# A change to a kernel

A Trainium2 kernel in raw Bass. Each change is traced through the code before it is run; then its result is given, and at the end why.

## The inputs

From the reference program:

~~~python
kernel_name = 'mk_decoder_postln_d2_seqx_r8_daa6f8'
~~~

The reference program's inputs, by name, type and shape:

~~~text
x: float32 [64, 64, 128]
ctx_1024: float32 [64, 64, 128]
mask_BxS2_bk0: bool [64, 64]
L0_attn_Wq: float32 [128, 128]
L0_attn_bq: float32 [128]
L0_attn_Wk: float32 [128, 128]
L0_attn_bk: float32 [128]
L0_attn_Wv: float32 [128, 128]
L0_attn_bv: float32 [128]
L0_attn_Wo: float32 [128, 128]
L0_attn_bo: float32 [128]
L0_attn_rel_bias: float32 [16, 257]
L0_xattn_Wq: float32 [128, 128]
L0_xattn_Wk: float32 [128, 128]
L0_xattn_Wv: float32 [128, 128]
L0_xattn_Wo: float32 [128, 128]
L0_ffn_Ws1: float32 [128, 64]
L0_ffn_Ws2: float32 [64, 128]
L0_ffn_W1: float32 [8, 128, 64]
L0_ffn_W2: float32 [8, 64, 128]
L0_ffn_Wr: float32 [128, 8]
L1_attn_proj_mat: float32 [8, 128]
L1_attn_Wq: float32 [128, 128]
L1_attn_bq: float32 [128]
L1_attn_Wk: float32 [128, 128]
L1_attn_bk: float32 [128]
L1_attn_Wv: float32 [128, 128]
L1_attn_bv: float32 [128]
L1_attn_Wo: float32 [128, 128]
L1_attn_bo: float32 [128]
L1_xattn_g1: float32 [128]
L1_xattn_b1: float32 [128]
L1_xattn_g2: float32 [128]
L1_xattn_b2: float32 [128]
L1_xattn_Wq: float32 [128, 1024]
L1_xattn_Wkv: float32 [128, 2048]
L1_xattn_Wout: float32 [1024, 128]
L1_ffn_norm1_w: float32 [128]
L1_ffn_w1: float32 [512, 128]
L1_ffn_act_scale: float32 [1]
L1_ffn_act_bias: float32 [1]
L1_ffn_norm2_w: float32 [512]
L1_ffn_w2: float32 [128, 512]
~~~

## The kernel

This version passes the check below. Parts that the changes do not touch are left out, as marked.

~~~python
from contextlib import ExitStack
import numpy as np
import concourse.bass as bass
from concourse import mybir
F32 = mybir.dt.float32
BF16 = mybir.dt.bfloat16
I32 = mybir.dt.int32
ALU = mybir.AluOpType
ACT = mybir.ActivationFunctionType
AX = mybir.AxisListType
P = 128
S = 64
B = 64
H = 16
DH = 8
NT = B * S // P
# ... lines 17 to 32 left out
def columns(widths):
    at, where = 0, {}
    for name, width in widths.items():
        where[name] = (at, at + width)
        at += width
    return where, at
# ... lines 39 to 44 left out
class Chain:
    def __init__(self, eng, sem, i, per):
        self.eng, self.sem, self.at, self.n = eng, sem, Count(i, per), 0
    def __call__(self, ins):
        self.n += 1
        ins.then_inc(self.sem, 1)
        self.eng.wait_ge(self.sem, self.at(self.n))
class Norm:
    def __init__(self, sb):
        self.sums, self.stats, self.moments = sb("sums", [P, T, P]), sb("stats", [P, T, 6]), sb("mom", [P, T, 2])
def residual_group(nc, c, norm, step, i, branch, x):
    step(nc.vector.tensor_tensor(norm.sums[:, :, :], branch, x, ALU.add))
    for t in range(T):
        last = nc.vector.bn_stats(norm.stats[:, t, :], norm.sums[:, t, :])
    step(last)
    nc.vector.tensor_scalar(c["stream"][:, bass.ds(i * T, T), :], norm.sums[:, :, :], 1.0, None, ALU.mult)
    for t in range(T):
        last = nc.vector.bn_aggr(norm.moments[:, t, :], norm.stats[:, t, :])
# ... lines 63 to 66 left out
def self_and_cross_attention_phase(nc, ctx, c, name):
    sb = lambda n, shape, dt=F32: ctx.enter_context(nc.sbuf_tensor(n, shape, dt))
    sem = lambda n: c["sem"](n)
    w, k = c["w"], c["const"]
    stream, moments, rstd, ps = c["stream"], c["moments"], c["rstd"], c["psum"]
# ... lines 72 to 93 left out
    a = {n: sem("a_" + n) for n in (shared + "scores softened based").split()}
    s = {n: sem("c_" + n) for n in (shared + "ctx_in0 ctx_in1 ctx_in2 staged ctx_stats ctx_measured cT_sb roped q16 qx rough").split()}
    variances, roots, inverses = sem("ac_variances"), sem("ac_roots"), sem("ac_inverses")
    with nc.Block() as block:
        @block.sync
        def _(sp):
            c["load_rest"](sp)
            for d in range(D):
                if d >= CTX_RING:
                    sp.wait_ge(s["xT_ps"], d - CTX_RING + 1)
                    sp.wait_ge(s["ctx_stats"], d - CTX_RING + 1)
                sp.dma_start(cs[:, d % CTX_RING, :, :], c["ctx"][:, 2 * d:2 * d + 2, :]).then_inc(s[f"ctx_in{d % CTX_RING}"], 16)
        @block.tensor
        def _(pe):
# ... lines 108 to 128 left out
            def a_scores(n):
# ... lines 130 to 134 left out
                for b in range(2):
                    for half in range(2):
                        rows = slice(half * S, half * S + S)
                        last = nc.tensor.matmul(ps[b * S:(b + 1) * S, half, :], a_QT[rows, d % 2, t * P + b * S:t * P + (b + 1) * S],
# ... lines 139 to 184 left out
            def rough(n):
# ... lines 186 to 192 left out
                for b in range(2):
                    for half in range(2):
                        rows = slice(half * S, half * S + S)
                        last = nc.tensor.matmul(ps[b * S:(b + 1) * S, half, :], QT16[rows, d % DUOS, t * P + b * S:t * P + (b + 1) * S],
                                                KX[rows, n % 2, b, :, :], start=True, stop=True)
                last.then_inc(s["rough"], 1)
            def scores(n):
# ... lines 200 to 206 left out
                for b in range(2):
                    for e in range(2):
                        for half in range(2):
                            rows = slice(half * S, half * S + S)
                            out = ps[e * S:e * S + S, TURNED + half, :].rearrange("p (j b q) -> p b j q", b=2, q=S)[:, b, :, :]
# ... lines 212 to 303 left out
        def _(act):
# ... lines 305 to 310 left out
            def a_project_in(d):
# ... lines 312 to 315 left out
                nc.scalar.activation(a_KT[:, d % 2, :], ps[:, IN2, 0:W], ACT.Identity, bias=w("a_bk")).then_inc(a["proj_sb"], 1)
                nc.scalar.activation(a_QT[:, d % 2, :], ps[:, IN2, W:2 * W], ACT.Identity, bias=c["bq_scaled"][:, :],
# ... lines 318 to 339 left out
            def exponent(n, s, of, scale):
# ... lines 341 to 344 left out
                nc.scalar.activation(of["probT"][:, n % 2, :, :], turned, ACT.Exp, scale=scale).then_inc(s["pT_sb"], 1)
# ... lines 346 to 393 left out
        def _(dve):
            def a_values(d):
# ... lines 396 to 398 left out
                for par in range(2):
# ... lines 400 to 402 left out
                    last = nc.vector.tensor_tensor(A["V2"][rows, d % V_RING, :, :, par * DH:(par + 1) * DH], src,
                                                   bv.unsqueeze(1).to_broadcast([S, BD, PAIRS, DH]), ALU.add)
                last.then_inc(a["v_sb"], 1)
            def a_soften(n):
# ... lines 407 to 411 left out
                nc.vector.tensor_tensor(a_prob[:, n % 2, :, :], ps[:, 0:2, :].rearrange("p a (h q) -> p (a h) q", q=S),
                                        c["relbias"][:, :, :], ALU.add).then_inc(a["softened"], 1)
                dve.wait_ge(a["softened"], n + 1)
                nc.vector.tensor_reduce(A["top"][:, n % 2, :], a_prob[:, n % 2, :, :], AX.X, ALU.max, negate=True).then_inc(a["tops"], 1)
# ... lines 416 to 450 left out
            def row_tops(n):
# ... lines 452 to 454 left out
                nc.vector.tensor_reduce(C["top"][:, n % 2, :], ps[:, 0:2, :].rearrange("p a (h q) -> p (a h) q", q=S), AX.X, ALU.max, negate=True
# ... lines 456 to 468 left out
            def residual(d, s, ready):
# ... lines 470 to 473 left out
                nc.vector.tensor_tensor(x, ps[:, OUT, 0:W].rearrange("p (t d) -> p t d", d=P), x, ALU.add).then_inc(s["out_read"], 1)
# ... lines 475 to 491 left out
            def variance(tiles, s):
                dve.wait_ge(s["measured"], tiles.stop)
                nc.vector.tensor_scalar(rstd[:, tiles], moments[:, tiles, 1], LN_EPS, None, ALU.add).then_inc(variances, 1)
# ... lines 495 to 580 left out
        def _(pool):
# ... lines 582 to 590 left out
            def with_bias(d):
                pool.wait_ge(a["xT_ps"], d + 1)
                nc.gpsimd.tensor_tensor(stream[:, 2 * d:2 * d + 2, :], stream[:, 2 * d:2 * d + 2, :],
                                        w("a_bo").unsqueeze(1).to_broadcast([P, 2, P]), ALU.add).then_inc(a["based"], 1)
            def queries_and_keys(d):
# ... lines 596 to 602 left out
                nc.gpsimd.tensor_tensor(QT[:, d % DUOS, :], ropes[:, 0, :], ropes[:, 1, :], ALU.add).then_inc(s["proj_sb"], 1)
                nc.gpsimd.tensor_tensor(KT[:, d % DUOS, :], ropes[:, 2, :], ropes[:, 3, :], ALU.add).then_inc(s["proj_sb"], 1)
# ... lines 605 to 621 left out
def experts_and_fourier_phase(nc, ctx, c, name):
    sb = lambda n, shape, dt=F32: ctx.enter_context(nc.sbuf_tensor(f"{name}_{n}", shape, dt))
    s = {n: c["sem"](f"{name}_{n}") for n in (
        "consts lifted staged based xT_ps xT_sb k_ps k_sb v_ps v_sb q_ps q_sb z_ps reduced rounded wrapped feats kv_ps kv_sb kvT_ps kvT_sb o_ps o_sb "
        "y_ps kept steps out_read mats_in ab_ps ab_sb mask_in ctx_in var root scales var2 root2 masked latents latent_steps0 latent_steps1").split()}
    e = {n: c["sem"](f"e_{n}") for n in (
        "staged xT_ps xT_sb logits_ps logits_read gap expgap router_steps barred up relued hidden lowered out_read measured "
        "variances roots inverses").split()}
    w, ps = c["w"], c["psum"]
# ... lines 631 to 670 left out
    logits, best, chosen = (room[:, at:at + T * E].rearrange("p (t e) -> p t e", e=E) for at in (3072, 3104, 3136))
# ... lines 672 to 695 left out
    with nc.Block() as block:
        @block.sync
        def _(sp):
            sp.dma_start(mats, c["l_mats"]).then_inc(s["mats_in"], 16)
            sp.dma_start(c["l_mask"][:, :], c["mask"]).then_inc(s["mask_in"], 16)
            sp.wait_ge(s["q_ps"], G)
            sp.dma_start(craw, c["ctx"][:, 0:2, :]).then_inc(s["ctx_in"], 16)
        @block.tensor
        def _(pe):
# ... lines 705 to 814 left out
            def latent_products(r):
# ... lines 816 to 821 left out
                for h in range(8 * (r % 2), 8 * (r % 2) + 8):
                    par = h % 2
                    rows = slice(par * S, par * S + S)
                    at = (h % 8 // 2) * P
                    last = nc.tensor.matmul(ps[:, 6 + par, at:at + P], mats[rows, of, h // 2, :], mats[rows, of + 1, h // 2, :],
# ... lines 827 to 855 left out
            def combine(g):
# ... lines 857 to 859 left out
                for t in range(T):
                    for q in range(Q4):
                        for half in range(2):
                            at = ((t % 2 * 2 + half) * Q4 + q) * P
                            toks = slice(t * P + half * S, t * P + half * S + S)
                            last = nc.tensor.matmul(ps[half * S:half * S + S, 6, t * P:(t + 1) * P], oT[:, q, toks], w("f_wo")[:, at:at + P],
# ... lines 866 to 918 left out
        def _(act):
# ... lines 920 to 928 left out
            def exponent(g):
                act.wait_ge(e["gap"], g + 1)
                nc.scalar.activation(gap, gap, ACT.Exp).then_inc(e["expgap"], 1)
# ... lines 932 to 945 left out
            def features(N):
# ... lines 947 to 967 left out
                nc.scalar.activation(cos, view(wrap[:, N % RING, :]), ACT.Sin, bias=half_pi[:, :], scale=-TWO_PI).then_inc(s["feats"], 1)
            def lift(N):
                act.wait_ge(s["z_ps"], N + 1)
                nc.scalar.activation(lifted[:, lifts_before(N) % 2, :], angles_at(N), ACT.Copy, bias=MAGIC).then_inc(s["lifted"], 1)
# ... lines 972 to 1044 left out
        def _(dve):
# ... lines 1046 to 1061 left out
            def bars(g):
                dve.wait_ge(e["expgap"], g + 1)
                nc.vector.tensor_scalar(gap, gap, 1.0, None, ALU.add).then_inc(e["router_steps"], 1)
# ... lines 1065 to 1074 left out
            def e_residual(g):
# ... lines 1076 to 1078 left out
                nc.vector.tensor_tensor(x, ps[:, OUT + g % 2, :].rearrange("p (t d) -> p t d", d=P), x, ALU.add).then_inc(e["out_read"], 1)
# ... lines 1080 to 1089 left out
            def variance(tiles):
                nc.vector.tensor_scalar(rstd[:, tiles], moments[:, tiles, 1], LN_EPS, None, ALU.add).then_inc(e["variances"], 1)
# ... lines 1092 to 1099 left out
            def keys(g):
                dve.wait_ge(s["k_ps"], g + 1)
                nc.vector.tensor_scalar(kT[:, :], ps[:, k_bank(g), :], turn_scale, kb[:, :], ALU.mult, ALU.add).then_inc(s["k_sb"], 1)
            def values(g):
                dve.wait_ge(s["v_ps"], g + 1)
                for n in range(4):
                    odd, b = divmod(n, 2)
                    half = slice(b * S, (b + 1) * S)
                    v = ps[half, x_bank(g), :].rearrange("p (a o h d) -> p o a h d", o=2, h=H, d=DH)[:, odd, :, :, :]
                    last = nc.vector.scalar_tensor_tensor(
                        vS[half, odd, :, :, n * DH:(n + 1) * DH], v, 1.0 / M,
                        vb[half, :].rearrange("p (h d) -> p h d", d=DH).unsqueeze(1).to_broadcast([S, T // 2, H, DH]), ALU.mult, ALU.add)
                last.then_inc(s["v_sb"], 1)
            def queries(g):
                dve.wait_ge(s["q_ps"], g + 1)
                nc.vector.tensor_scalar(qT[:, :], ps[:, k_bank(g), :], turn_scale, qb[:, :], ALU.mult, ALU.add).then_inc(s["q_sb"], 1)
            def reduce_(N):
# ... lines 1117 to 1120 left out
                else:
                    dve.wait_ge(s["z_ps"], N + 1)
                    nc.vector.tensor_scalar(whole[:, :], z, MAGIC, MAGIC, ALU.add, ALU.subtract).then_inc(s["rounded"], 1)
# ... lines 1124 to 1134 left out
            def residual(g):
# ... lines 1136 to 1138 left out
                nc.vector.tensor_tensor(x, ps[:, 6, :].rearrange("p (t d) -> p t d", d=P), x, ALU.add).then_inc(s["out_read"], 1)
# ... lines 1140 to 1142 left out
                last.then_inc(s["steps"], 1)
                dve.wait_ge(s["steps"], g + 1)
# ... lines 1145 to 1147 left out
            def variances():
                dve.wait_ge(s["mask_in"], 16)
                nc.vector.tensor_scalar(keep[:, :], c["l_mask"][:, 0:NT], 1.0, None, ALU.mult)
                nc.vector.tensor_scalar(drop[:, :], c["l_mask"][:, 0:NT], -1.0, 1.0, ALU.mult, ALU.add).then_inc(s["masked"], 1)
                dve.wait_ge(s["kept"], G - 1)
                nc.vector.tensor_scalar(c["rstd"][:, 0:MEASURED], c["moments"][:, 0:MEASURED, 1], LN_EPS, None, ALU.add)
                nc.vector.tensor_scalar(rstdc[:, :], c["ctx_moments"][:, :, 1], LN_EPS, None, ALU.add).then_inc(s["var"], 1)
            def scales():
# ... lines 1156 to 1164 left out
                nc.vector.tensor_scalar(rstd2[:, 0:MEASURED], rstd2[:, 0:MEASURED], LN_EPS, None, ALU.add).then_inc(s["var2"], 1)
# ... lines 1166 to 1174 left out
            def first_latents():
# ... lines 1176 to 1182 left out
                nc.vector.tensor_tensor(lat[:, :, :], gx[:, 0, :, :], wide(w("l_b2")), ALU.add).then_inc(s["latent_steps0"], 1)
# ... lines 1184 to 1231 left out
                            values(g + 1)
                        if n == KEYS + 7:
                            queries(g + 1)
                if g >= 1 and n == 4:
                    residual(g - 1)
        @block.gpsimd
        def _(pool):
            nc.gpsimd.tensor_tensor(projX[:, :, :], w("f_proj").unsqueeze(1).to_broadcast([P, H, M]),
                                    c["const"]("headmask").unsqueeze(2).to_broadcast([P, H, M]), ALU.mult).then_inc(s["consts"], 1)
            for g in range(G):
                if g >= 1:
                    pool.wait_ge(s["xT_ps"], g)
                    pool.wait_ge(s["based"], g)
                if (g + 1) * T > LATE.start:
                    pool.wait_ge(e["inverses"], 3)
                if g >= 1:
                    for t in range(T):
                        tile = g * T + t
                        last = nc.gpsimd.tensor_scalar(xs[:, t, :], c["stream"][:, tile, :], c["moments"][:, tile, 0:1],
                                                       c["rstd"][:, tile:tile + 1], ALU.subtract, ALU.mult)
                    last.then_inc(s["staged"], 1)
                pool.wait_ge(s["staged"], g + 1)
                nc.gpsimd.tensor_tensor(c["stream"][:, g * T:(g + 1) * T, :], xs[:, :, :],
                                        w("f_bo").unsqueeze(1).to_broadcast([P, T, P]), ALU.add).then_inc(s["based"], 1)
            pool.wait_ge(s["latents"], 1)
            nc.gpsimd.tensor_tensor(gx[:, 1, :, :], cx[:, :, :], wide(w("l_g1")), ALU.mult).then_inc(s["latent_steps1"], 1)
            pool.wait_ge(s["latent_steps1"], 1)
            nc.gpsimd.tensor_tensor(cx[:, :, :], gx[:, 1, :, :], wide(w("l_b1")), ALU.add).then_inc(s["latent_steps1"], 1)
            pool.wait_ge(s["latent_steps1"], 2)
            pool.wait_ge(s["masked"], 1)
            nc.gpsimd.tensor_tensor(gx[:, 1, :, :], cx[:, :, :], first_two(keep), ALU.mult).then_inc(s["latent_steps1"], 1)
            pool.wait_ge(s["latent_steps1"], 3)
            pool.wait_ge(s["latent_steps0"], 4)
            nc.gpsimd.tensor_tensor(cx[:, :, :], gx[:, 0, :, :], gx[:, 1, :, :], ALU.add)
def latents_bitlinear_phase(nc, ctx, c, name, out):
    sb = lambda n, shape, dt=F32: ctx.enter_context(nc.sbuf_tensor(f"{name}_{n}", shape, dt))
    s = {n: c["sem"](f"{name}_{n}") for n in (
# ... lines 1269 to 1275 stand in the diff
    out = out.rearrange("(n k) s d -> (k s) n d", k=2)
    QB = 4
    Q = B // QB
    TQ = 2
    HID = 512
    HC = HID // P
    MAGIC = 1.5 * 2.0 ** 23
    EPS_NORM, EPS_Q = 1e-8, 1e-5
    rstd2, rstdc, keep, drop, bias = c["l_rstd2"], c["l_rstdc"], c["l_keep"], c["l_drop"], sb("bias", [P, B])
    LATE = slice((G - 1) * T, NT)
    A, N = c["l_A"], c["l_N"]
    mask = c["l_mask"]
    mags, wscale = sb("mags", [P, 2]), sb("wscale", [P, 2])
    ones32 = sb("ones32", [P, P])
    wq, wmean, eps = sb("wq", [P, 2, HID], BF16), sb("wmean", [P, 2]), sb("eps", [P, 1])
    raw = [w("b_w1"), w("b_w2")]
    craw, lat, cx = sb("craw", [P, 2, TQ, P]), c["l_lat"], c["l_cx"]
    gx = sb("gx", [P, 2, TQ, P])
    XT, XT16 = sb("XT", [P, 3, QB, 2, S]), sb("XT16", [P, 3, QB, 2, S], BF16)
# ... lines 1295 to 1301 stand in the diff
    yT = sb("yT", [P, TQ * P])
    stats, mom1, mom3 = sb("stats", [P, TQ, 6]), sb("mom1", [P, TQ, 2]), sb("mom3", [P, TQ, 2])
    roots = sb("roots", [P, 2, TQ])
    xn, xi, xiT = sb("xn", [P, TQ, P]), sb("xi", [P, TQ, P], BF16), sb("xiT", [P, TQ * P], BF16)
    amax, xscale, deq = sb("amax", [P, TQ]), sb("xscale", [P, TQ]), sb("deq", [P, TQ])
    r, hh, hn = sb("r", [P, TQ, HID]), sb("hh", [P, TQ, HID]), sb("hn", [P, TQ, HID])
    ss2, amax2, hscale, deq2 = sb("ss2", [P, TQ]), sb("amax2", [P, TQ]), sb("hscale", [P, TQ]), sb("deq2", [P, TQ])
    hi, hiT = sb("hi", [P, TQ, HID], BF16), sb("hiT", [P, TQ, HID], BF16)
    z3, std3, normed = sb("z3", [P, TQ, P]), sb("std3", [P, TQ]), sb("normed", [P, 2, TQ, P])
    FIRST, LAST = -9, B + 26
    RO, SC, GA, SU, YB = 0, 2, 4, 6, 7
    def job(step, first):
        n, rest = divmod(step - first, QB)
        return n if rest == 0 and 0 <= n < Q else None
    def chunk(step, first):
        n, k = divmod(step - first, QB)
        return (n, k) if 0 <= n < Q else (None, None)
    def heads_at(q, k):
        return GA if q == 0 and k % 2 == 1 else RO
    with nc.Block() as block:
        @block.sync
        def _(sp):
            def context_in(q):
                if q >= 3:
                    sp.wait_ge(s["scaled"], q - 1)
                sp.dma_start(craw[:, q % 2, :, :], c["ctx"][:, TQ * q:TQ * q + TQ, :]).then_inc(s[f"ctx_in{q % 2}"], 16)
            def spread(p):
                sp.wait_ge(s["recip"], p + 1)
                if p >= 2:
# ... lines 1331 to 1338 stand in the diff
            context_in(1)
            context_in(2)
            for i in range(FIRST, LAST):
                if i % 2 == 0 and 0 <= i - 2 < B:
                    spread((i - 2) // 2)
                if job(i, -16) is not None and job(i, -16) >= 3:
                    context_in(job(i, -16))
                if job(i, 26) is not None:
                    store(job(i, 26))
            for n in range(2):
                sp.wait_ge(s[f"stored{n}"], 16 * Q // 2)
        @block.tensor
        def _(pe):
            def banks_free(i):
                if job(i - 1, -6) is not None:
                    pe.wait_ge(s["XT_sb"], job(i - 1, -6) + 1)
                if job(i - 1, 0) is not None:
                    pe.wait_ge(s["X_sb"], job(i - 1, 0) + 1)
                if job(i - 1, 10) is not None:
                    pe.wait_ge(s["out_read"], job(i - 1, 10) + 1)
                if job(i - 1, 15) is not None:
                    pe.wait_ge(s["r_sb"], TQ * (job(i - 1, 15) + 1))
                if job(i - 1, 21) is not None:
                    pe.wait_ge(s["hiT_sb"], TQ * (job(i - 1, 21) + 1))
            def scores(b):
                q, k = divmod(b, QB)
                if b >= 1:
                    pe.wait_ge(s["exped"], b)
                pe.wait_ge(s["th_sb"], QB * (q + 1))
                for n in range(2):
                    nc.tensor.matmul(ps[:, SC + n, :], XT[:, q % 3, k, :, :], th[:, q % 2, k, 8 * n:8 * n + 8, :], start=True, stop=False)
            def shift(b):
                pe.wait_ge(s["top"], b + 1)
                for j in range(PAIRS):
                    last = nc.tensor.matmul(ps[:, SC + j // 4, (j % 4) * P:(j % 4 + 1) * P],
                                            top[:, b % 4, j:j + 1].to_broadcast([P, P]), ident16[:, :], start=False, stop=(j % 4 == 3))
                last.then_inc(s["scores"], 1)
            def heads(q, k):
                at = heads_at(q, k)
                if q >= 1:
                    pe.wait_ge(s["th_sb"], QB * q + k)
                elif k >= 2:
                    pe.wait_ge(s["th_sb"], k - 1)
                pe.wait_ge(s["XT_sb"], q + 1)
                for j in range(QB):
                    last = nc.tensor.matmul(ps[:, at + j // 2, (j % 2) * 256:(j % 2 + 1) * 256], A[:, QB * k + j, :], XT[:, q % 3, :, 1, :],
                                            start=True, stop=True)
                last.then_inc(s["th_ps"], 1)
            def gather(b):
                q, k = divmod(b, QB)
                pe.wait_ge(s["X_sb"], q + 1)
                pe.wait_ge(s["exped"], b + 1)
# ... lines 1391 to 1406 stand in the diff
                    pe.wait_ge(s["staged"], q)
                for t in range(TQ):
                    nc.tensor.transpose(ps[:, SC + 1, t * P:(t + 1) * P], lat[:, t, :], ident)
                for t in range(TQ):
                    last = nc.tensor.transpose(ps[:, SC + 1, 256 + t * P:256 + (t + 1) * P], cx[:, t, :], ident)
                last.then_inc(s["latT_ps"], 1)
            def keys_back(q):
                pe.wait_ge(s["XT_sb"], q + 1)
                for b in range(QB):
                    last = nc.tensor.transpose(ps[:, SC, b * P:(b + 1) * P], XT[:, q % 3, b, :, :], ident)
                last.then_inc(s["X_ps"], 1)
            def combine(q, k):
                if q == 0 and k == 0:
                    pe.wait_ge(s["wsteps"], 1)
                if k == 0:
                    pe.wait_ge(s["px_sb"], QB * q + QB)
                    if q >= 1:
                        pe.wait_ge(s["yT_sb"], q)
                for h in range(QB * k, QB * k + QB):
                    last = nc.tensor.matmul(ps[:, YB, 0:256], N[:, h, :], px[:, q % 2, h, :, :], start=(h == 0), stop=(h == H - 1))
                if k == QB - 1:
                    last.then_inc(s["y_ps"], 1)
            def turn_back(q):
                pe.wait_ge(s["yT_sb"], q + 1)
                for t in range(TQ):
                    last = nc.tensor.transpose(ps[:, SC, t * P:(t + 1) * P], yT[:, t * P:(t + 1) * P], ident)
                last.then_inc(s["yt_ps"], 1)
            def rough(b):
                q, k = divmod(b, QB)
                pe.wait_ge(s["th_sb"], QB * (q + 1))
                pe.wait_ge(s["XT16"], q + 1)
                for j in range(PAIRS):
                    last = nc.tensor.matmul(ps[:, RO + j // 4, (j % 4) * P:(j % 4 + 1) * P], th16[:, q % 2, k, 2 * j:2 * j + 2, :],
                                            XT16[:, q % 3, k, :, :], start=True, stop=True)
                last.then_inc(s["rough"], 1)
            def tokens_turned(q):
                pe.wait_ge(s["x_ready"], q + 1)
                for t in range(TQ):
                    last = nc.tensor.matmul(ps[:, SU, t * P:(t + 1) * P], xi[:, t, :], ident16[:, :], start=True, stop=True)
                last.then_inc(s["x_ps"], 1)
            def hidden(q):
# ... lines 1448 to 1450 left out
                for t in range(TQ):
                    nc.tensor.matmul(ps[:, SC + t, :], xiT[:, t * P:(t + 1) * P], wq[:, 0, :], start=True, stop=True).then_inc(s["h_ps"], 1)
            def hidden_turned(q):
                pe.wait_ge(s["q_ready"], q + 1)
                for t in range(TQ):
                    for n in range(HC):
                        last = nc.tensor.matmul(ps[:, SC + t, n * P:(n + 1) * P], hi[:, t, n * P:(n + 1) * P], ident16[:, :],
                                                start=True, stop=True)
                    last.then_inc(s["q_ps"], 1)
            def down(q):
                pe.wait_ge(s["hiT_sb"], TQ * (q + 1))
                for t in range(TQ):
                    for n in range(HC):
                        last = nc.tensor.matmul(ps[:, SU, t * P:(t + 1) * P], hiT[:, t, n * P:(n + 1) * P], wq[:, 1, n * P:(n + 1) * P],
                                                start=(n == 0), stop=(n == HC - 1))
                last.then_inc(s["d_ps"], 1)
            for i in range(FIRST, LAST):
                if i == -6:
                    pe.wait_ge(s["mags"], 1)
                    nc.tensor.matmul(ps[:, YB, 0:2], ones32[:, :], mags[:, :], start=True, stop=True).then_inc(s["mag_ps"], 1)
                banks_free(i)
                if 0 <= i < B:
# ... lines 1473 to 1477 left out
                if job(i, 13) is not None:
                    pairs = min(max(0, (i - 2) // 2 + 1), B // 2)
                    pe.wait_ge(s["sums_read"], pairs)
                    tokens_turned(job(i, 13))
                if 0 <= i - 2 < B:
                    gather(i - 2)
                if i % 2 == 1 and 0 <= i < B:
                    if job(i, 13) is not None:
                        pe.wait_ge(s["xiT_sb"], job(i, 13) + 1)
                    if job(i - 1, 22) is not None:
                        pe.wait_ge(s["d_read"], job(i - 1, 22) + 1)
                    sums((i - 1) // 2)
                if 0 <= i < B:
                    pe.wait_ge(s["exped"], i + 1)
                if job(i, -6) is not None:
                    columns_in(job(i, -6))
                if job(i, 0) is not None:
                    keys_back(job(i, 0))
                if job(i, 10) is not None:
                    turn_back(job(i, 10))
                if job(i, 15) is not None:
                    hidden(job(i, 15))
                if job(i, 21) is not None:
                    hidden_turned(job(i, 21))
                if job(i, 22) is not None:
                    pe.wait_ge(s["sums_read"], min(i // 2, B // 2))
                    if job(i - 1, 13) is not None or job(i - 9, 13) is not None:
                        pe.wait_ge(s["xiT_sb"], min(Q, (i - 13) // QB + 1))
                    down(job(i, 22))
                q, k = chunk(i, 6)
                if q is not None:
                    combine(q, k)
                if 0 <= i + 1 < B:
                    q, k = chunk(i, -5)
                    if q is not None:
                        pe.wait_ge(s["th_sb"], QB * q + k + 1)
                    rough(i + 1)
        @block.scalar
        def _(act):
            def exponent(b):
# ... lines 1518 to 1527 stand in the diff
                nc.scalar.copy(th[:, q % 2, :, QB * k:QB * k + QB, :].rearrange("p b h s -> p h b s"),
                               ps[:, at:at + 2, :].rearrange("p a (h b s) -> p (a h) b s", h=2, b=QB))
                if q >= 2:
                    act.wait_ge(s["rough"], QB * (q - 1))
                nc.scalar.copy(th16[:, q % 2, :, QB * k:QB * k + QB, :].rearrange("p b h s -> p h b s"),
                               ps[:, at:at + 2, :].rearrange("p a (h b s) -> p (a h) b s", h=2, b=QB)).then_inc(s["th_sb"], 1)
            def keep_columns(q):
                act.wait_ge(s["latT_ps"], q + 1)
                nc.scalar.copy(XT[:, q % 3, :, 1, :], ps[:, SC + 1, 0:256].rearrange("p (b s) -> p b s", s=S))
                nc.scalar.copy(XT[:, q % 3, :, 0, :], ps[:, SC + 1, 256:512].rearrange("p (b s) -> p b s", s=S)).then_inc(s["XT_sb"], 1)
                act.wait_ge(s["XT_sb"], q + 1)
                nc.scalar.copy(XT16[:, q % 3, :, :, :], XT[:, q % 3, :, :, :]).then_inc(s["XT16"], 1)
            def keep_keys(q):
                act.wait_ge(s["X_ps"], q + 1)
                nc.scalar.copy(X[:, q % 2, :, :], ps[:, SC, :].rearrange("p (b d) -> p b d", d=P)).then_inc(s["X_sb"], 1)
            def keep_y(q):
                act.wait_ge(s["y_ps"], q + 1)
                if q >= 1:
                    act.wait_ge(s["yt_ps"], q)
                nc.scalar.copy(yT[:, :], ps[:, YB, 0:256]).then_inc(s["yT_sb"], 1)
            def tokens_turned(q):
                act.wait_ge(s["x_ps"], q + 1)
                nc.scalar.copy(xiT[:, :], ps[:, SU, 0:256]).then_inc(s["xiT_sb"], 1)
            def activate(q):
                act.wait_ge(s["deq1"], q + 1)
                if q == 0:
                    act.wait_ge(s["wsteps"], 5)
                if q >= 1:
                    act.wait_ge(s["ss2"], q)
                for t in range(TQ):
                    act.wait_ge(s["h_ps"], TQ * q + t + 1)
                    nc.scalar.activation(r[:, t, :], ps[:, SC + t, :], ACT.Relu, scale=deq[:, t:t + 1]).then_inc(s["r_sb"], 1)
                act.wait_ge(s["r_sb"], TQ * q + TQ)
                nc.scalar.activation(r[:, :, :], r[:, :, :], ACT.Square).then_inc(s["squared"], 1)
            def measure(q):
                act.wait_ge(s["hh"], q + 1)
                for t in range(TQ):
                    last = nc.scalar.activation(r[:, t, :], hh[:, t, :], ACT.Square, accum_out=ss2[:, t:t + 1])
                last.then_inc(s["ss2"], 1)
            def roots_of(q1, q2, q3):
# ... lines 1568 to 1570 left out
                if q2 is not None:
                    act.wait_ge(s["ss2"], q2 + 1)
                    nc.scalar.activation(ss2[:, :], ss2[:, :], ACT.Sqrt, bias=eps[:, :], scale=1.0 / HID).then_inc(s["root2b"], 1)
                if q3 is not None:
                    act.wait_ge(s["var3"], q3 + 1)
                    nc.scalar.activation(std3[:, :], std3[:, :], ACT.Sqrt).then_inc(s["root3"], 1)
            def hidden_turned(q):
                for t in range(TQ):
                    act.wait_ge(s["q_ps"], TQ * q + t + 1)
                    nc.scalar.copy(hiT[:, t, :], ps[:, SC + t, :]).then_inc(s["hiT_sb"], 1)
# ... lines 1581 to 1584 left out
            for i in range(FIRST, LAST):
                if 0 <= i < B:
# ... lines 1587 to 1607 left out
        def _(dve):
            count = [0]
            def step(ins):
                count[0] += 1
                ins.then_inc(s["steps"], 1)
                dve.wait_ge(s["steps"], count[0])
# ... lines 1614 to 1628 left out
            def row_tops(b):
# ... lines 1630 to 1632 left out
                nc.vector.tensor_reduce(top[:, b % 4, :], ps[:, RO:RO + 2, :].rearrange("p a (j n) -> p (a j) n", n=P), AX.X, ALU.max,
                                        negate=True).then_inc(s["top"], 1)
            def invert(p):
                dve.wait_ge(s["sums"], p + 1)
                if p >= 2:
                    for n in range(2):
                        dve.wait_ge(s[f"share{n}{p % 2}"], 128 * (p // 2))
                nc.vector.transpose(turned[:, :], ps[:, SU, :]).then_inc(s["sums_read"], 1)
                dve.wait_ge(s["sums_read"], p + 1)
                step(nc.vector.reciprocal(small[:, :], turned[:, :].rearrange("p (j n) -> p j n", n=32)[:, :, 0]))
                nc.vector.transpose(recip[:, p % 2, :], small[:, :].unsqueeze(2).to_broadcast([P, 16, 32])).then_inc(s["recip"], 1)
            def divide(b):
                q, k = divmod(b, QB)
                dve.wait_ge(s["px_ps"], b + 1)
                dve.wait_ge(s[f"share{b % 2}{b // 2 % 2}"], 128 * (b // 4 + 1))
                if k == 0 and q >= 2:
                    dve.wait_ge(s["y_ps"], q - 1)
                nc.vector.tensor_tensor(px[:, q % 2, :, k, :], ps[:, GA:GA + 2, :].rearrange("p a (h s) -> p (a h) s", s=S),
                                        share[:, (b // 2) % 2, b % 2, :, :].rearrange("p a (h s) -> p (a h) s", s=S),
                                        ALU.mult).then_inc(s["px_sb"], 1)
            def residual(q):
                x = stream[:, TQ * q:TQ * q + TQ, :]
                dve.wait_ge(s["yt_ps"], q + 1)
                nc.vector.tensor_tensor(x, ps[:, SC, 0:256].rearrange("p (t d) -> p t d", d=P), x, ALU.add).then_inc(s["out_read"], 1)
            def residual_moments(q):
# ... lines 1658 to 1664 left out
                step(nc.vector.tensor_scalar(roots[:, 0, :], mom1[:, :, 1], LN_EPS, None, ALU.add))
                step(nc.vector.reciprocal(roots[:, 1, :], roots[:, 0, :]))
                step(nc.vector.tensor_tensor(roots[:, 1, :], roots[:, 1, :], mom1[:, :, 1], ALU.mult))
                nc.vector.tensor_scalar(roots[:, 1, :], roots[:, 1, :], EPS_NORM, None, ALU.add).then_inc(s["var1"], 1)
            def quantise(values, to, scales, biggest, inverse):
# ... lines 1670 to 1674 left out
                for t in range(TQ):
                    last = nc.vector.tensor_scalar(values[:, t, :], values[:, t, :], scales[:, t:t + 1], MAGIC, ALU.mult, ALU.add)
                step(last)
                return nc.vector.tensor_scalar(to[:, :, :], values[:, :, :], MAGIC, 127.0, ALU.subtract, ALU.min)
            def tokens(q):
# ... lines 1680 to 1688 left out
                step(nc.vector.tensor_reduce(amax[:, :], xn[:, :, :], AX.X, ALU.max, apply_absolute_value=True))
# ... lines 1690 to 1696 left out
            def scaled_hidden(q):
# ... lines 1698 to 1701 left out
                nc.vector.tensor_scalar(hh[:, :, :], r[:, :, :], w("b_as"), w("b_ab"), ALU.mult, ALU.add).then_inc(s["hh"], 1)
            def hidden_biggest(q):
                dve.wait_ge(s["hn"], q + 1)
                step(nc.vector.tensor_reduce(amax2[:, :], hn[:, :, :], AX.X, ALU.max, apply_absolute_value=True))
# ... lines 1706 to 1712 left out
            def down_read(q):
                dve.wait_ge(s["d_ps"], q + 1)
                if q >= 1:
                    dve.wait_ge(s["normed"], q)
                for t in range(TQ):
                    last = nc.vector.scalar_tensor_tensor(z3[:, t, :], ps[:, SU, t * P:(t + 1) * P], deq2[:, t:t + 1],
                                                          stream[:, TQ * q + t, :], ALU.mult, ALU.add)
                last.then_inc(s["d_read"], 1)
            def down_moments(q):
                dve.wait_ge(s["d_read"], q + 1)
                for t in range(TQ):
                    last = nc.vector.bn_stats(stats[:, t, :], z3[:, t, :])
                step(last)
                for t in range(TQ):
                    last = nc.vector.bn_aggr(mom3[:, t, :], stats[:, t, :])
                step(last)
                nc.vector.tensor_scalar(std3[:, :], mom3[:, :, 1], LN_EPS, None, ALU.add).then_inc(s["var3"], 1)
            def normalise(q):
                dve.wait_ge(s["root3"], q + 1)
                step(nc.vector.reciprocal(std3[:, :], std3[:, :]))
                if q >= 2:
                    dve.wait_ge(s[f"stored{q % 2}"], 16 * (q // 2))
                for t in range(TQ):
                    last = nc.vector.tensor_scalar(normed[:, q % 2, t, :], z3[:, t, :], mom3[:, t, 0:1], std3[:, t:t + 1],
                                                   ALU.subtract, ALU.mult)
                last.then_inc(s["normed"], 1)
            def late_scales():
                nc.vector.tensor_scalar(rstd[:, LATE], moments[:, LATE, 1], LN_EPS, None, ALU.add).then_inc(s["stats2"], 1)
                nc.vector.tensor_scalar(bias[:, :], mask[:, NT:NT + B], 1e30, 1e30, ALU.mult, ALU.subtract).then_inc(s["masked"], 1)
                dve.wait_ge(s["root2"], 1)
                nc.vector.reciprocal(rstd[:, LATE], rstd[:, LATE]).then_inc(s["prep"], 1)
                dve.wait_ge(s["prep"], 1)
                nc.vector.tensor_tensor(rstd2[:, LATE], moments[:, LATE, 1], rstd[:, LATE], ALU.mult).then_inc(s["prep"], 1)
                dve.wait_ge(s["prep"], 2)
                nc.vector.tensor_tensor(rstd2[:, LATE], rstd2[:, LATE], rstd[:, LATE], ALU.mult).then_inc(s["prep"], 1)
                dve.wait_ge(s["prep"], 3)
                nc.vector.tensor_scalar(rstd2[:, LATE], rstd2[:, LATE], LN_EPS, None, ALU.add).then_inc(s["stats2"], 1)
                dve.wait_ge(s["root2"], 2)
                nc.vector.reciprocal(rstd2[:, LATE], rstd2[:, LATE]).then_inc(s["prep"], 1)
# ... lines 1752 to 1757 stand in the diff
                for n in range(2):
                    last = nc.vector.tensor_reduce(mags[:, n:n + 1], raw[n], AX.X, ALU.add, apply_absolute_value=True)
                last.then_inc(s["mags"], 1)
            def weights_quantised():
                dve.wait_ge(s["mag_ps"], 1)
                nc.vector.tensor_scalar(wmean[:, :], ps[:, YB, 0:2], 1.0 / (P * HID), EPS_Q, ALU.mult, ALU.max).then_inc(s["wsteps"], 1)
                dve.wait_ge(s["wsteps"], 1)
                nc.vector.reciprocal(wscale[:, :], wmean[:, :]).then_inc(s["wsteps"], 1)
                dve.wait_ge(s["wsteps"], 2)
                for n in range(2):
                    last = nc.vector.tensor_scalar(r[:, n, :], raw[n], wscale[:, n:n + 1], None, ALU.mult)
                last.then_inc(s["wsteps"], 1)
                dve.wait_ge(s["wsteps"], 3)
                nc.vector.tensor_scalar(r[:, :, :], r[:, :, :], MAGIC, MAGIC, ALU.add, ALU.subtract).then_inc(s["wsteps"], 1)
                dve.wait_ge(s["wsteps"], 4)
                nc.vector.tensor_scalar(wq[:, :, :], r[:, :, :], -1.0, 1.0, ALU.max, ALU.min).then_inc(s["wsteps"], 1)
            late_scales()
# ... lines 1775 to 1780 stand in the diff
                    row_tops(i)
                if job(i, 12) is not None:
                    tokens(job(i, 12))
                if job(i, 20) is not None:
                    hidden_biggest(job(i, 20))
                if job(i, 21) is not None:
                    hidden_quantised(job(i, 21))
                if job(i, 26) is not None:
                    normalise(job(i, 26))
                if job(i, 11) is not None:
                    residual_moments(job(i, 11))
                if job(i, 23) is not None:
# ... lines 1793 to 1798 stand in the diff
                    invert((i - 1) // 2)
                if job(i, 12) is not None:
                    tokens_quantised(job(i, 12))
                if job(i, 17) is not None:
                    scaled_hidden(job(i, 17))
                if job(i, 10) is not None:
                    residual(job(i, 10))
                if job(i, 22) is not None:
                    down_read(job(i, 22))
        @block.gpsimd
        def _(pool):
            wide = lambda a: a.unsqueeze(1).to_broadcast([P, TQ, P])
            group = lambda a, q: a[:, TQ * q:TQ * q + TQ].unsqueeze(2).to_broadcast([P, TQ, P])
            def prepare(q):
                pool.wait_ge(s["scaled"], q + 1)
                nc.gpsimd.tensor_tensor(gx[:, 0, :, :], lat[:, :, :], wide(w("l_g2")), ALU.mult)
                nc.gpsimd.tensor_tensor(gx[:, 1, :, :], cx[:, :, :], wide(w("l_g1")), ALU.mult).then_inc(s["prep0"], 1)
                pool.wait_ge(s["prep0"], q)
                nc.gpsimd.tensor_tensor(lat[:, :, :], gx[:, 0, :, :], wide(w("l_b2")), ALU.add)
                nc.gpsimd.tensor_tensor(cx[:, :, :], gx[:, 1, :, :], wide(w("l_b1")), ALU.add).then_inc(s["prep1"], 1)
                pool.wait_ge(s["prep1"], q)
                nc.gpsimd.tensor_tensor(gx[:, 0, :, :], cx[:, :, :], group(keep, q), ALU.mult)
                nc.gpsimd.tensor_tensor(gx[:, 1, :, :], lat[:, :, :], group(drop, q), ALU.mult).then_inc(s["prep2"], 1)
                pool.wait_ge(s["prep2"], q)
                nc.gpsimd.tensor_tensor(cx[:, :, :], gx[:, 0, :, :], gx[:, 1, :, :], ALU.add).then_inc(s["staged"], 1)
            def normed_hidden(q):
                pool.wait_ge(s["hh"], q + 1)
                if q >= 1:
                    pool.wait_ge(s["q_ready"], q)
                nc.gpsimd.tensor_tensor(hn[:, :, :], hh[:, :, :], w("b_n2").unsqueeze(1).to_broadcast([P, TQ, HID]), ALU.mult
                                        ).then_inc(s["hn"], 1)
            for i in range(FIRST, LAST):
                if job(i, -8) is not None and job(i, -8) >= 1:
                    prepare(job(i, -8))
                if job(i, 18) is not None:
                    normed_hidden(job(i, 18))
def build(nc, ins, out):
    where_w, n_w = columns(WEIGHTS)
# ... lines 1837 to 1839 left out
    with ExitStack() as ctx:
        sb = lambda n, shape, dt=F32: ctx.enter_context(nc.sbuf_tensor(n, shape, dt))
# ... lines 1842 to 1853 left out
        c = {
# ... lines 1855 to 1860 left out
            "l_lat": sb("l_lat", [P, 2, P]), "l_cx": sb("l_cx", [P, 2, P]), "l_mask": sb("l_mask", [P, NT + B], mybir.dt.uint8),
# ... lines 1862 to 1866 left out
        def load_rest(sp):
            x = ins["x"].rearrange("(n k) s d -> (k s) n d", k=2)
            sp.dma_start(c["stream"][:, FIRST_TILES + NEXT_TILES:NT, :], x[:, FIRST_TILES + NEXT_TILES:NT, :]).then_inc(c["x_rest"], 16)
            sp.dma_start(early[:, n_first:n_early], ins["weights"][:, n_first:n_early]).then_inc(loaded_rest, 16)
            sp.dma_start(late[:, :], ins["weights"][:, n_early:n_w]).then_inc(loaded_rest, 16)
# ... lines 1872 to 1879 left out
        with nc.Block() as block:
            @block.sync
            def _(sp):
                x = ins["x"].rearrange("(n k) s d -> (k s) n d", k=2)
                sp.dma_start(c["stream"][:, 0:FIRST_TILES, :], x[:, 0:FIRST_TILES, :]).then_inc(loaded, 16)
                sp.dma_start(early[:, 0:n_first], ins["weights"][:, 0:n_first]).then_inc(loaded, 16)
                sp.dma_start(c["stream"][:, FIRST_TILES:FIRST_TILES + NEXT_TILES, :],
# ... lines 1887 to 1908 left out
def laid_out(inp):
# ... lines 1910 to 1943 left out
    mask = np.concatenate([m.reshape(NT, P).T, np.concatenate([m.T, np.ones((S, B), bool)])], 1)
# ... lines 1945 to 1959 left out
def kernel(**inputs):
# ... lines 1961 to 1965 left out
    out = nc.dram_tensor("out", (B, S, P), F32, kind="ExternalOutput").ap()
    build(nc, ins, out)
    return run_bass_kernel_spmd(nc, [{f"in_{n}": a for n, a in arrays.items()}], core_ids=[0]).results[0]["out"]
~~~

## The check

Each version is built for the chip and then run in the instruction-level simulator with its race detector on. The run must end, and the outputs must be finite and agree with the reference within bounds. A version can fail by a data race, a semaphore race, a deadlock, NaN or inf, wrong values, a read of memory that it has not written, or a refusal by the build. The simulator fills memory that was never written with NaN and refuses most reads of bytes that still belong to an earlier tile.

## Change 1, to the kernel above

~~~diff
--- before.py
+++ after.py
@@ -1269,7 +1269,7 @@
         "masked stats2 root2 prep mags mag_ps wsteps quant "
         "ctx_in0 ctx_in1 scaled prep0 prep1 prep2 staged latT_ps XT_sb XT16 X_ps X_sb th_ps th_sb rough top scores exped sums sums_read recip share00 share01 share10 share11 "
         "px_ps px_sb y_ps yT_sb yt_ps out_read var1 root1 x_ready x_ps xiT_sb deq1 h_ps r_sb squared hh ss2 root2b hn q_ready q_ps hiT_sb "
-        "d_ps d_read var3 root3 normed stored0 stored1 steps asteps").split()}
+        "d_ps d_read var3 root3 normed stored0 stored1 steps asteps folded sides").split()}
     w, ps = c["w"], c["psum"]
     stream, moments, rstd, momc = c["stream"], c["moments"], c["rstd"], c["ctx_moments"]
     ident, ident16 = c["const"]("ident"), c["ident16"]
@@ -1295,7 +1295,8 @@
     X = sb("X", [P, 2, QB, P])
     th, th16 = sb("th", [P, 2, QB, H, S]), sb("th16", [P, 2, QB, H, S], BF16)
     top = sb("top", [P, 4, PAIRS], BF16)
-    prob = sb("prob", [P, 4, 2, 512])
+    prob = sb("prob", [P, 3, 2, 512])
+    half, sides = sb("half", [P, 2, 512]), sb("sides", [P, 64])
     recip, turned, small = sb("recip", [P, 2, 512]), sb("turned", [P, 512]), sb("small", [P, 16])
     share = sb("share", [P, 2, 2, 2, 512])
     px = sb("px", [P, 2, H, QB, S])
@@ -1331,8 +1332,8 @@
                     sp.wait_ge(s["px_sb"], 2 * p - 2)
                 for n in range(4):
                     for m in range(4):
-                        sp.dma_start(share[32 * m:32 * m + 32, p % 2, n // 2, n % 2, :], recip[32 * n:32 * n + 32, p % 2, :]
-                                     ).then_inc(s[f"share{n // 2}{p % 2}"], 16)
+                        sp.dma_start(share[32 * m:32 * m + 32, p % 2, n % 2, n // 2, :], recip[32 * n:32 * n + 32, p % 2, :]
+                                     ).then_inc(s[f"share{n % 2}{p % 2}"], 16)
             def store(q):
                 sp.wait_ge(s["normed"], q + 1)
                 sp.dma_start(out[:, TQ * q:TQ * q + TQ, :], normed[:, q % 2, :, :]).then_inc(s[f"stored{q % 2}"], 16)
@@ -1391,16 +1392,16 @@
                 if b >= 1:
                     pe.wait_ge(s["px_sb"], b)
                 for n in range(2):
-                    last = nc.tensor.matmul(ps[:, GA + n, :], X[:, q % 2, k, :], prob[:, b % 4, n, :], start=True, stop=True)
+                    last = nc.tensor.matmul(ps[:, GA + n, :], X[:, q % 2, k, :], prob[:, b % 3, n, :], start=True, stop=True)
                 last.then_inc(s["px_ps"], 1)
             def sums(p):
-                pe.wait_ge(s["exped"], 2 * p + 2)
+                pe.wait_ge(s["folded"], 2 * p + 2)
+                if p == 0:
+                    pe.wait_ge(s["sides"], 2)
                 if p >= 1:
                     pe.wait_ge(s["sums_read"], p)
-                for b in range(2):
-                    for n in range(2):
-                        at = 32 * (2 * b + n)
-                        last = nc.tensor.matmul(ps[at:at + 32, SU, :], ones32[:, 0:32], prob[:, (2 * p + b) % 4, n, :], start=True, stop=True)
+                for n in range(2):
+                    last = nc.tensor.matmul(ps[64 * n:64 * n + 64, SU, :], sides[:, :], half[:, n, :], start=True, stop=True)
                 last.then_inc(s["sums"], 1)
             def columns_in(q):
                 if q >= 1:
@@ -1518,10 +1519,10 @@
                 act.wait_ge(s["scores"], b + 1)
                 if b == 0:
                     act.wait_ge(s["masked"], 1)
-                if b >= 4:
-                    act.wait_ge(s["px_ps"], b - 3)
-                    act.wait_ge(s["sums"], b // 2 - 1)
-                nc.scalar.activation(prob[:, b % 4, :, :], ps[:, SC:SC + 2, :], ACT.Exp, bias=bias[:, b:b + 1]).then_inc(s["exped"], 1)
+                if b >= 3:
+                    act.wait_ge(s["px_ps"], b - 2)
+                    act.wait_ge(s["folded"], b - 2)
+                nc.scalar.activation(prob[:, b % 3, :, :], ps[:, SC:SC + 2, :], ACT.Exp, bias=bias[:, b:b + 1]).then_inc(s["exped"], 1)
             def keep_heads(q, k):
                 act.wait_ge(s["th_ps"], QB * q + k + 1)
                 at = heads_at(q, k)
@@ -1752,6 +1753,19 @@
                 dve.wait_ge(s["prep"], 4)
                 nc.vector.tensor_tensor(rstd2[:, LATE], rstd2[:, LATE], rstd[:, LATE], ALU.mult).then_inc(s["prep"], 1)
                 dve.wait_ge(s["prep"], 5)
+            def fold(b):
+                dve.wait_ge(s["exped"], b + 1)
+                if b >= 2 and b % 2 == 0:
+                    dve.wait_ge(s["sums"], b // 2)
+                at = b % 2 * S
+                nc.vector.tensor_tensor(half[at:at + S, :, :], prob[0:S, b % 3, :, :], prob[S:P, b % 3, :, :], ALU.add
+                                        ).then_inc(s["folded"], 1)
+                dve.wait_ge(s["folded"], b + 1)
+            def sides_made():
+                nc.vector.memset(sides[:, :], 0.0).then_inc(s["sides"], 1)
+                dve.wait_ge(s["sides"], 1)
+                nc.vector.memset(sides[0:S, 0:32], 1.0)
+                nc.vector.memset(sides[S:P, 32:64], 1.0).then_inc(s["sides"], 1)
             def weights_measured():
                 nc.vector.memset(ones32[:, :], 1.0)
                 nc.vector.memset(eps[:, :], EPS_NORM)
@@ -1775,6 +1789,7 @@
             for i in range(FIRST, LAST):
                 if i == -7:
                     weights_measured()
+                    sides_made()
                 if i == -3:
                     weights_quantised()
                 if 0 <= i < B:
@@ -1793,6 +1808,8 @@
                     down_moments(job(i, 23))
                 if job(i, -9) is not None:
                     prepare(job(i, -9))
+                if 0 <= i < B:
+                    fold(i)
                 if 0 <= i - 2 < B:
                     divide(i - 2)
                 if i % 2 == 1 and 0 <= i < B:
~~~

### Trace

1. The hunks in order:
- Semaphore list: `folded` and `sides` are added.
- Buffers: `prob` goes from 4 slots to 3; `half` [P, 2, 512] and `sides` [P, 64] are new, all fp32.
- `spread`: the third and fourth indices of `share` become `n % 2, n // 2`, and the semaphore becomes `share{n % 2}{p % 2}`.
- `gather`: `prob[:, b % 3, ...]`.
- `sums`: four matmuls with M=32 become two with M=64, from `sides` and `half` into bank SU; it waits on `folded` and `sides`.
- `exponent`: slot `b % 3`, with waits `px_ps` and `folded` at b - 2.
- DVE: `fold` and `sides_made` are new.
- DVE loop: `sides_made()` runs at i = -7, and `fold(i)` runs after `prepare` and before `divide(i - 2)`.

2. Space and names. `prob` falls from 16384 to 12288 bytes per partition. `half` adds 4096 and `sides` adds 256, so growth is 256 bytes. The base total cannot be formed from the printed lines, and the growth is small. Two more semaphores are taken; how `c["sem"]` hands them out is left out.

3. Row mapping of the sums. `sides[0:S, 0:32] = 1` selects rows 0-63 of `half`, which are even b. `sides[S:P, 32:64] = 1` selects rows 64-127, odd b. The matmul for n writes `ps[64n:64n+64, SU, :]`, so row group 2n + b (32 rows each) holds the sum for column half n and parity b. For n=1, b=0 that is partitions 64-95. Previously the group was 2b + n. Is `spread` consistent with this? Its group index g = 2n + b goes to `share[.., p % 2, g % 2, g // 2]` = `[b][n]`. `divide` reads `share[:, (b // 2) % 2, b % 2, :, :]`, with the remaining axis n. They agree.

4. `share` counts. For each parity, g takes two values and m takes four, so 8 DMAs of 16 give 128 per pair. `divide(b)` waits 128 * (b // 4 + 1) on `share{b % 2}{b // 2 % 2}`. For b=5: p=2, `share10`, 256; pairs 0 and 2 have then added 256. `invert` waits 128 * (p // 2) on both parities: unchanged and reachable.

5. The `prob` ring. `exponent(3)` overwrites slot 0. It waits `px_ps` >= 1 (gather 0) and `folded` >= 1 (fold 0). In the middle, b=30 waits 28 of each, covering b=27 in slot 0. Last, b=63 waits 61, covering b=60. PE no longer reads `prob` in `sums`, so these are all the readers. Closed by `act.wait_ge(s["folded"], b - 2)` and the `px_ps` wait.

6. The `half` buffer. fold(0) writes rows 0-63 and fold(1) rows 64-127; `sums(0)` waits `folded` >= 2. fold(2) waits `sums` >= 1 before overwriting, and fold(3) follows it on the same queue after that wait. fold(62) waits 31, and `sums(31)` waits 64. All 128 rows are written before the first read, since the two folds cover both halves and both column blocks.

7. `sides`. The whole [128, 64] tile is zeroed, incremented to 1 and waited for. Two memsets on disjoint bytes follow, the later one incrementing to 2. Can PE at 2 see the first of the pair unfinished? The VectorE queue is strict FIFO, and the Trainium skill's "VectorE: DVE Perf Modes" says that the next op does not start until the pipe empties, unless it is not held, with the caveat that this is no visibility fence. `sums(0)` also needs `folded` >= 2, many waited DVE instructions later, so the bytes are long landed. Both increments come from DVE in order, so no threshold is ambiguous.

8. Could the new DVE link in `sums` close a cycle? At odd i, PE issues `gather(i - 2)`, then `sums((i - 1) // 2)`, which needs fold(i). At i=1: fold(1) needs `exped` 2, thus scores(1) and top(1), and `row_tops(1)` needs `rough(1)`, issued by PE at i=0. DVE's work before fold(1) does not need `sums(0)`. `exponent(1)` has no ring wait. At i=13 ACT gives `xiT_sb` after PE's `tokens_turned(0)`, issued earlier in the same PE trip. At i=21, `hidden_quantised(0)` stands before fold(21); PE's `hidden_turned(0)` comes after `sums(10)`, but it consumes the quantised result rather than producing it. At i=23, `down_moments(0)` needs `d_read` from `down_read` at i=22, whose `down(0)` was issued at i=22. At even i=22, fold(22) waits `sums` >= 11, which is `sums(10)`, issued at i=21. The last is i=63: `sums(31)` waits 64, and fold(63) needs only `exped` 64. No cycle shows; ACT's loop order is left out.

9. PSUM bank SU. Both new matmuls write it on the same 64 columns, K=128, M=64, N=512 fp32, exactly one bank, starting at partitions 0 and 64. They use disjoint quadrants, so `start=True` of the second does not disturb the first. The earlier read by `invert` is behind `pe.wait_ge(s["sums_read"], p)`, and `tokens_turned` keeps its waits.

10. Operand legality of the memsets and matmuls: starts are 0 and 64, dtypes are fp32 on both sides, and `sides` has 64 columns for 64 output partitions. Nothing here breaks a rule.

11. Operand legality of the fold: `nc.vector.tensor_tensor(half[at:at + S, :, :], prob[0:S, b % 3, :, :], prob[S:P, b % 3, :, :], ALU.add)`. Both tensor inputs are in SBUF. The first starts at partition 0, quadrant 0; the second starts at partition 64, quadrant 2. Is that allowed? The skill page "VectorE: DVE Perf Modes" states that the compiler back end compares the start partitions of the SBUF inputs of `tensor_tensor` and refuses the instruction with NCC_IBIR297 when they differ. Here they differ, 0 against 64, for every b. The output start (0 or 64) plays no part in that comparison.

12. Does the wait after the fold rescue it? `dve.wait_ge(s["folded"], b + 1)` holds later DVE instructions until the fold is complete. By the same page, that removes exposure to the chip hang, because later instructions then have a wait on it. It does not change the start partitions, so the refusal of step 11 is untouched. If the build path did not apply that comparison, the instruction would compute the right sum lane by lane, and steps 3 to 9 would carry it to a pass.

13. Weighing. Mapping, ring reuse, counts and bank use all close. One fault stands: the fold's two SBUF inputs start at different partitions, a static property met at build time on every schedule, before any simulation. The remaining doubt is whether this build applies that comparison, since the wait handles the hang half of the rule. The forecast is a refusal by the build at the first fold.

Verdict before the run: the build refuses it (chance of passing: 36 in 100).

### Result

The version passed the check. It also gave the right result on a Trainium2 chip.

## Why change 1 passed

A near version failed with a data race:

~~~text
RaceCondition: Serialization hazard (Vector (DVE) instruction with SBUF inputs in different quadrants then Vector (DVE) read through the second SBUF read interface): the earlier instruction is DVE instruction #1353 and engine DVE is only synchronized with DVE instructions through #1352 when the current instruction issues; the earlier instruction's two SBUF tensor inputs start in different quadrants (groups of 32 partitions), the current one has two SBUF tensor inputs or may run in a two-port perf mode (trn2: and reads a quadrant of the earlier one's second input), and the engine does not wait until it is empty before any instruction after the earlier one, the current one included: it can han [cut]
~~~

From that version to this one:

~~~diff
--- before.py
+++ after.py
@@ -1761,4 +1761,5 @@
                 nc.vector.tensor_tensor(half[at:at + S, :, :], prob[0:S, b % 3, :, :], prob[S:P, b % 3, :, :], ALU.add
                                         ).then_inc(s["folded"], 1)
+                dve.wait_ge(s["folded"], b + 1)
             def sides_made():
                 nc.vector.memset(sides[:, :], 0.0).then_inc(s["sides"], 1)
~~~

The riskiest instruction is the new fold: its inputs `prob[0:S, b % 3, :, :]` and `prob[S:P, b % 3, :, :]` are both in SBUF and start at partitions 0 and 64, so in different quadrants. The VectorE skill page says that a later Vector instruction which reads the second input's quadrant through the second SBUF read interface, with no wait on the fold, no explicit drain and no held instruction after the fold, up to and including the later one, can hang with it on trn2. `dve.wait_ge(s["folded"], b + 1)` follows every fold, so DVE issues nothing more until that fold is complete. The only increments of `folded` are one per fold, so the value b + 1 names exactly this one.

The near version lacks only that line. Its message names DVE #1353, whose two inputs start in different quadrants, with DVE synchronized only through #1352 when the later instruction issues. That #1353 is a fold is likely, since the message prints no operands; the later instruction is not named.

The rest holds. Slot `b % 3` is freed by `px_ps` and `folded` at b - 2, `half` by `sums` at b // 2, and the `n % 2, n // 2` indices in `spread` match the new row order 2n + b. The version also gave the right result on a chip.

The trace in hindsight. Step 11 went wrong. It quoted the fold and took the skill page's sentence that the compiler back end refuses a `tensor_tensor` with differing start partitions (NCC_IBIR297) as the likelier outcome for this build, though steps 12 and 13 left open whether the build applies it. The page does say so, and this version nevertheless built, passed and ran on a chip; page and result disagree here, and no message shows why.

Step 12 had the deciding rule: the wait after the fold removes the hang exposure. The same page describes that hang as conditional on a missing wait, and the added `dve.wait_ge(s["folded"], b + 1)` has no other reader to serve, since PE and ACT wait on `folded` themselves. That pointed to an operand pair meant to be used with a wait. Step 13 ranked the refusal first instead.

Step 9 speaks loosely of "the same 64 columns"; the two matmuls use different output partitions, 0-63 and 64-127, and the same 512 free columns. Its conclusion stands.

To carry over. When a change adds a VectorE instruction whose two SBUF inputs start in different quadrants, check that DVE waits on its completion or has an explicit drain before a later instruction that reads the second input's quadrant through the second SBUF read interface, unless an instruction after the first, up to and including that later one, is held; in this case that wait sufficed for the checker, and the chip gave the right result.
